# A change to a kernel

A Trainium2 kernel in raw Bass. Each change is traced through the code before it is run; then its result is given, and at the end why.

## The inputs

The reference program's inputs, by name, type and shape:

~~~text
L0_attn_x: float32 [2, 4096, 512]
L0_attn_Wk: float32 [512, 512]
L0_attn_Wr: float32 [512, 512]
L0_attn_Wo: float32 [512, 512]
L0_attn_time_decay: float32 [512]
L0_attn_time_first: float32 [512]
L0_ffn_gamma1: float32 [512]
L0_ffn_Wq: float32 [512, 512]
L0_ffn_bq: float32 [512]
L0_ffn_Wdown: float32 [512, 64]
L0_ffn_bdown: float32 [64]
L0_ffn_Wup: float32 [64, 1024]
L0_ffn_bup: float32 [1024]
L0_ffn_Wo: float32 [512, 512]
L0_ffn_bo: float32 [512]
L0_ffn_gamma2: float32 [512]
L0_ffn_Wg: float32 [512, 8]
L0_ffn_bg: float32 [8]
L0_ffn_We: float32 [8, 512, 512]
~~~

## The kernel

This version passes the check below. Parts that the changes do not touch are left out, as marked.

~~~python
from contextlib import ExitStack
import numpy as np
import concourse.bass as bass
from concourse import mybir
P = 128
B, L, C = 2, 4096, 512
T = 256
SUB = T // P
NT = B * L // T
CB = C // P
H, HD = 16, 32
LAT = 64
E = 8
G = 32
NJ = T // G
HF = CB // 2
F = H // CB
XS = 2048.0
NEG_INF = -1e38
ZMAX = 87.0
LN_EPS, RMS_EPS = 1e-5, 1e-6
SCAN_ROWS = 3 * HD + NJ
ALU = mybir.AluOpType
ACT = mybir.ActivationFunctionType
AX = mybir.AxisListType.X
F32, F16, I32 = mybir.dt.float32, mybir.dt.float16, mybir.dt.int32
RMAX = bass.bass_isa.ReduceOp.max
class Tile:
    def __init__(self, n, par, chunk):
        self.n, self.par, self.chunk = n, par, chunk
    def back(self, d):
        if isinstance(self.n, int) and self.n < d:
            return None
        return Tile(self.n - d, (self.par - d) % 2, None)
class Steps:
    def __init__(self, sem, unit=1, **counts):
        self.sem, self.unit, self.first, self.total = sem, unit, {}, 0
        for step, count in counts.items():
            self.first[step] = (self.total, count)
            self.total += count
    def done(self, tile, step, k=-1):
        first, count = self.first[step]
        assert k < count
        k = k % count
        return self.sem, tile.n * (self.total * self.unit) + (first + k + 1) * self.unit
BIG = ["k", "r", "o1", "q", "o2"] + [f"e{e}" for e in range(E)]
FIRST = ["k", "r", "o1", "q", "o2", "d", "g", "u"]
TURNED = ("k", "r", "o1")
IX = {name: n for n, name in enumerate(FIRST)}
BQ, BD, BU = 8, 9, 10
O_, C_, Q_, K_ = 8, 9, 10, 11
E0 = 12
IX |= {f"e{e}": E0 + e for e in range(E)}
NW = E0 + E
GAMMA_OF = {"q": 0, "d": 0, "g": 1} | {f"e{e}": 1 for e in range(E)}
SPLITS = [(name, b) for name in BIG[:5] for b in range(CB)] + [("d", b) for b in range(CB)] \
    + [("g", b) for b in range(CB)] + [("u", 0)] + [(name, b) for name in BIG[5:] for b in range(CB)]
def splits_in(i, k):
    if i == 0:
        small = {12: SPLITS[20:24], 13: SPLITS[24:28], 14: SPLITS[28:29]}
        return SPLITS[8 + k:9 + k] if k < 12 else small.get(k, [])
    return SPLITS[29 + 2 * k:31 + 2 * k]
def split_done(name, b=-1):
    return max(n for n, (x, c) in enumerate(SPLITS) if x == name and (b < 0 or c == b)) + 1
ATT_USES = ([("T", 0), ("T", 1), ("D", 0), ("Q", 0), ("Q", 1), ("K", 0), ("K", 1), ("V", 0), ("V", 1),
             ] + [("M", k) for k in range(8)] + [("S", 0)]
            + [x for k in range(7) for x in (("S", k + 1), ("PV", k))] + [("PV", 7)]
            + [("O", 0), ("O", 1), ("T2", 0), ("T2", 1), ("G", 0)])
ATT_RING = 4
ATT_BANK = {use: n % ATT_RING for n, use in enumerate(ATT_USES)}
def att_before(use):
    n = ATT_USES.index(use)
    for m in range(n - 1, -1, -1):
        if ATT_BANK[ATT_USES[m]] == ATT_BANK[use]:
            return ATT_USES[m], False
    for m in range(len(ATT_USES) - 1, -1, -1):
        if ATT_BANK[ATT_USES[m]] == ATT_BANK[use]:
            return ATT_USES[m], True
ORDER = [
    ("moe_acc", 0), ("att_stats", 0), ("moe_gate", 0), ("mix_turn", 0), ("att_norm", 0), ("moe", 0),
    ("moe", 1), ("att_rest", 0), ("att_turn", 0), ("mix_k", 0), ("att_latent", 0), ("att_q", 0),
    ("att_up", 0), ("mix_v", 0), ("mix_decay", 0), ("moe", 2), ("mix_exp", 0),
    ("mix_sum", 0), ("att_vt", 0), ("moe", 3), ("mix_rec", 0), ("mix_rec", 1), ("mix_scan", 0), ("moe", 4),
    ("att_max", 0), ("att_max", 1), ("moe", 5), ("att_max", 2), ("att_max", 3), ("att_m", 0), ("mix_num", 0),
    ("moe", 6), ("mix_gate", 0), ("moe", 7), ("mix_split", 0), ("mix_decay", 1), ("att_scores", 0),
    ("att_scores", 1), ("moe", 8), ("mix_exp", 1), ("att_probs", 0), ("att_scores", 2), ("att_probs", 1),
    ("mix_sum", 1), ("mix_rec", 2), ("pre_load", 0), ("att_scores", 3), ("moe", 9), ("att_probs", 2),
    ("att_scores", 4), ("att_probs", 3), ("att_scores", 5), ("moe", 10), ("att_probs", 4), ("mix_rec", 3),
    ("att_scores", 6), ("mix_scan", 1), ("att_probs", 5), ("att_scores", 7), ("moe", 11), ("att_probs", 6),
    ("att_probs", 7), ("att_back", 0), ("moe", 12), ("moe", 13), ("mix_num", 1), ("mix_gate", 1),
    ("att_project", 0), ("att_square", 0), ("att_norm2", 0), ("pre_stats", 0), ("mix_split", 1), ("moe", 14),
    ("moe", 15), ("att_turn2", 0), ("moe_store", 0), ("pre_norm", 0), ("mix_project", 0), ("att_gate", 0),
]
def build(nc, x, wk, wr, wo1, decay, first, gamma1, wq, bq, wdown, bdown, wup, bup, wo2, bo, gamma2,
          wg, bg, we, ident_in, kmask_in, qmask_in, out):
    with ExitStack() as ctx:
        def sb(name, shape, dt=F32):
            return ctx.enter_context(nc.sbuf_tensor(name, shape, dt))
        def sem(name):
            return ctx.enter_context(nc.semaphore(name))
        ctx.enter_context(nc.allow_non_contiguous_dma(reason="short columns of constants"))
        bank = [ctx.enter_context(nc.psum_tensor(f"bank{n}", [P, 512], F32)) for n in range(8)]
        moe_bank, mix_bank, att_bank = bank[0:2], bank[2:4], bank[4:8]
        w16 = {name: sb(f"w_{name}", [P, 2, CB, C], F16) for name in BIG}
        w16["d"] = sb("w_d", [P, 2, CB, 2 * LAT], F16)
        w16["g"] = sb("w_g", [P, 2, CB, E], F16)
        w16["u"] = sb("w_u", [P, 2, 2 * C], F16)
        ident = sb("ident", [P, P])
        wcol, ucol = sb("wcol", [P, CB]), sb("ucol", [P, CB])
        gam = sb("gam", [P, 2, CB])
        bqcol, bkcol, bvcol, bdcol = sb("bqcol", [P, CB]), sb("bkcol", [P, CB]), sb("bvcol", [P, CB]), sb("bdcol", [P, 1])
        bqs, bks, bds = sb("bqs", [P, CB]), sb("bks", [P, CB]), sb("bds", [P, 1])
        bo_row, bg_row = sb("bo_row", [P, C]), sb("bg_row", [P, SUB, E])
        mx = sb("mx", [P, NW, CB])
        bound, pw2, inv = sb("bound", [P, NW + 4]), sb("pw2", [P, NW]), sb("inv", [P, NW])
        scl = sb("scl", [P, NW, CB])
        col = sb("col", [P, 24])
        ee = sb("ee", [P, SUB, E])
        half4 = sb("half4", [P, 2, SUB])
        half = half4[:, 0, :]
        eps_ln, eps_rms, idle = sb("eps_ln", [P, SUB]), sb("eps_rms", [P, SUB]), sb("idle", [P, 1])
        ones4 = sb("ones4", [P, CB])
        names = ["k", "v", "o", "o_hi", "c", "q", "kk", "vv", "soft", "ot_hi", "x2", "g", "t0", "t1", "t2", "t3", "t4"]
        colof = {name: col[:, n:n + 1] for n, name in enumerate(names)}
        xk = sb("xk", [P, 1024])
        xk_rows = xk[:, :].rearrange("p (s c) -> p s c", s=SUB)
        k32 = xk[:, :].rearrange("p (b t) -> p b t", b=CB)
        v32 = sb("v32", [P, CB, T])
        xo16 = sb("xo16", [P, 2, CB, T], F16)
        wkv = sb("wkv", [P, 3, HF, T + 1])
        e1, e2, ev, zz = (sb(n, [P, HF, T]) for n in ("e1", "e2", "ev", "zz"))
        carry = [sb(f"carry{b}", [P, 3, CB]) for b in range(B)]
        st1, mv1 = sb("st1", [P, SUB, 6]), sb("mv1", [P, SUB, 2])
        ve1, rs1, nb1 = sb("ve1", [P, SUB]), sb("rs1", [P, SUB]), sb("nb1", [P, SUB])
        x1 = [sb(f"x1_{n}", [P, SUB, C]) for n in range(2)]
        x2 = sb("x2", [P, SUB, C])
        hrow = sb("hrow", [P, SUB * C])
        h_rows = hrow[:, :].rearrange("p (s c) -> p s c", s=SUB)
        on = hrow[:, :].rearrange("p (g d) -> p g d", d=HD)
        ht = sb("ht", [P, 1024])
        ht16 = ht[:, :].bitcast(F16).rearrange("p (l b t) -> p l b t", l=2, b=CB)
        ot32 = ht[:, :].rearrange("p (b t) -> p b t", b=CB)
        c32, c16 = sb("c32", [P, T]), sb("c16", [P, T], F16)
        t32 = sb("t32", [P, 2, T])
        qo16 = sb("qo16", [P, 2, CB, T], F16)
        k16 = sb("k16", [P, 2, CB, T], F16)
        va32 = ht[:, :].rearrange("p (g b j) -> p g b j", g=G, b=CB)
        vp = sb("vp", [P, G, HD + 1])
        qs, ks = sb("qs", [P, G, F, CB * NJ], F16), sb("ks", [P, G, F, CB * NJ], F16)
        pr = sb("pr", [P, 2, 4 * P])
        mcol, mturn, m16 = sb("mcol", [P, G]), sb("mturn", [P, CB * NJ]), sb("m16", [P, 2, CB * NJ], F16)
        rden = sb("rden", [P, G])
        st2, mv2 = sb("st2", [P, SUB, 6]), sb("mv2", [P, SUB, 2])
        var2, rs2, nb2 = sb("var2", [P, 2, SUB]), sb("rs2", [P, 2, SUB]), sb("nb2", [P, 2, SUB])
        ve3, rs3 = sb("ve3", [P, SUB]), sb("rs3", [P, SUB])
        msq = sb("msq", [P, SUB])
        gl, gmx, gsum = sb("gl", [P, SUB, E]), sb("gmx", [P, SUB]), sb("gsum", [P, SUB])
        gates = sb("gates", [P, SUB, E])
        h2t = sb("h2t", [P, 2, CB, T], F16)
        acc = sb("acc", [P, SUB, C])
        def grouped(split16, half_):
            return split16[:, half_, :, :].rearrange("p b t -> p (b t)").rearrange("p (g b j) -> p g b j", g=G, b=CB)
        def as_f32(flat):
            return flat.bitcast(F32).rearrange("p (b c) -> p b c", c=C)
        home = {"k": [as_f32(qs[:, :, :, :].rearrange("p g f x -> p (g f x)"))],
                "r": [as_f32(ks[:, :, :, :].rearrange("p g f x -> p (g f x)"))]}
        for name, after in zip(BIG[2:], BIG[3:]):
            home[name] = [as_f32(w16[after][:, :, :, :].rearrange("p l b c -> p (l b c)"))]
        home[BIG[-1]] = [as_f32(h2t[:, :, :, :].rearrange("p l b t -> p (l b t)")), acc[:, :, :]]
        d32 = hrow[:, 0:512].rearrange("p (b c) -> p b c", b=CB)
        g32 = hrow[:, 512:512 + CB * E].rearrange("p (b c) -> p b c", b=CB)
        u32 = x2[:, :, :].rearrange("p s c -> p (s c)")
        def f32_block(name, b):
            if name in ("d", "g"):
                return (d32 if name == "d" else g32)[:, b, :]
            if name == "u":
                return u32
            parts = home[name]
            size = CB // len(parts)
            return parts[b // size][:, b % size, :]
        def w16_block(name, half_, b):
            return w16["u"][:, half_, :] if name == "u" else w16[name][:, half_, b, :]
        def turned(n):
            return bank[n % 2][:, :]
        const_in, smalls_in = sem("const_in"), sem("smalls_in")
        weight_in = {name: sem(f"weight_in_{name}") for name in BIG}
        masks_in = sem("masks_in")
        set_dve, set_act, set_pool = sem("set_dve"), sem("set_act"), sem("set_pool")
        hi_done, lo_done, turn_done = sem("hi_done"), sem("lo_done"), sem("turn_done")
        x_in = Steps(sem("x_in"), 16, x=1)
        res_in = Steps(sem("res_in"), 16, x=1)
        stack_in = Steps(sem("stack_in"), 16, qk=24)
        m_in = Steps(sem("m_in"), 16, m=2 * F)
        stored = Steps(sem("stored"), 16, out=1)
        mix_pe = Steps(sem("mix_pe"), T=2, K=2, V=2, O=2)
        mix_act = Steps(sem("mix_act"), x_hi=2, k=2, v=2, r_0=1, e1_0=2, e2_0=1, th_0=1, o_hi_0=1,
                        r_1=1, e1_1=2, e2_1=1, th_1=1, o_hi_1=1)
        wkv_steps = ("carry", 1), ("pp", 2), ("z", 2), ("zc", 1), ("b", 2), ("rec", 2), ("ev", 1), ("a", 2), ("keep", 1), ("bv", 1), \
            ("num", 1), ("frac", 1), ("y", 1), ("gated", 1), ("o_lo", 1)
        wkv_pool = ("d1", 1), ("d2", 1), ("den", 1)
        pre_dve = Steps(sem("pre_dve"), stats=2, idle=1, aggr=2, shift=1)
        pre_act = Steps(sem("pre_act"), norm=2)
        pre_pool = Steps(sem("pre_pool"), eps=1, rstd=1)
        mix_dve = Steps(sem("mix_dve"), x_lo=2,
                        **{f"{s}_{h}": c for h in (0, 1) for s, c in wkv_steps}, x1=2)
        mix_pool = Steps(sem("mix_pool"), **{f"{s}_{h}": c for h in (0, 1) for s, c in wkv_pool})
        att_pe = Steps(sem("att_pe"), **{f"{n}{k}": 1 for n, k in ATT_USES})
        att_act = Steps(sem("att_act"), h=2, xn=2, h_hi=2, c=2, q=8, k=8, v=4, ex=8, ot_hi=2, sq=2,
                        h2=2, h2_hi=2)
        att_dve = Steps(sem("att_dve"), stats=2, idle=1, aggr=2, var=2, shift=2, h_lo=2, c_lo=1,
                        vt=1, smax=8, m_turn=1, m_hi=1, m_lo=1, norm=16, ot=1, ot_lo=2, x2=2, h2_lo=2)
        gate_dve = Steps(sem("gate_dve"), gl=1, gmax=1, gsub=1, gsum=1, grec=1, gmul=1, gates=1)
        gate_act = Steps(sem("gate_act"), ge=1)
        att_pool = Steps(sem("att_pool"), rstd=1, xb=2, q_lo=4, k_lo=4, rms=2)
        acc_pool = Steps(sem("acc_pool"), acc=2)
        moe_pe = Steps(sem("moe_pe"), u=2 * E)
        moe_dve = Steps(sem("moe_dve"), u=2 * E)
        def mix_reader(use, k):
            return {"T": (mix_dve, "x_lo", k), "K": (mix_act, "k", k), "V": (mix_act, "v", k),
                    "O": (mix_dve, "x1", k)}[use]
        def att_reader(use, k):
            return {"T": (att_dve, "h_lo", k), "D": (att_act, "c", 0), "Q": (att_act, "q", 4 * k + 2),
                    "K": (att_act, "k", 4 * k + 2), "V": (att_act, "v", 2 * k + 1),
                    "M": (att_dve, "smax", k), "S": (att_act, "ex", k), "PV": (att_dve, "norm", 2 * k + 1),
                    "O": (att_dve, "x2", k), "T2": (att_dve, "h2_lo", k),
                    "G": (gate_dve, "gl", 0)}[use]
        def pipeline(eng, steps, split=None, between=None):
            def iteration(i, par, chunk):
                flat = isinstance(i, int)
                tiles = {}
                if not flat or i + 1 < NT:
                    tiles["pre"] = Tile(i + 1, 1 - par, chunk + par)
                if not flat or i < NT:
                    tiles["mix"] = Tile(i, par, chunk)
                if not flat or 1 <= i <= NT:
                    tiles["att"] = Tile(i - 1, 1 - par, None)
                if not flat or 2 <= i:
                    tiles["moe"] = Tile(i - 2, par, chunk - 1)
                for name, k in ORDER:
                    stage_name = name.split("_")[0]
                    if split and name == "moe" and flat and i < 2:
                        split(i, k)
                    if name in steps and stage_name in tiles:
                        steps[name](tiles[stage_name], k)
            for name, k in ORDER:
                if name in steps and name.startswith("pre"):
                    steps[name](Tile(0, 0, 0), k)
            if between:
                between()
            for i in range(4):
                iteration(i, i % 2, i // 2)
            with eng.Fori(0, (NT - 6) // 2) as pair:
                for par in range(2):
                    iteration(pair * 2 + (4 + par), par, pair + 2)
            for i in range(NT - 2, NT + 2):
                iteration(i, i % 2, i // 2)
        weight_dram = {"k": wk, "r": wr, "o1": wo1, "q": wq, "o2": wo2}
        weight_dram |= {f"e{e}": we[e] for e in range(E)}
        block = ctx.enter_context(nc.Block())
        def rows(dram, tile):
            view = dram[tile.par].rearrange("(n s p) c -> n p s c", s=SUB, p=P)
            if isinstance(tile.chunk, int):
                return view[tile.chunk]
            return view[bass.ds(tile.chunk, 1)].rearrange("n p s c -> (n p) s c")
        @block.sync
        def _(sp):
            def load_weight(name):
                view = weight_dram[name].rearrange("(b p) c -> p b c", p=P)
                b = 0
                for part in home[name]:
                    sp.dma_start(part, view[:, b:b + part.shape[1], :]).then_inc(weight_in[name], 16)
                    b += part.shape[1]
            for name in FIRST[:5]:
                load_weight(name)
            sp.dma_start(ident[:, :], ident_in).then_inc(const_in, 16)
            for tile_, dram in ((wcol, decay), (ucol, first), (gam[:, 0, :], gamma1), (gam[:, 1, :], gamma2), (bqcol, bq)):
                sp.dma_start(tile_[:, :], dram.rearrange("(b p) -> p b", p=P)).then_inc(const_in, 16)
            bup_v = bup.rearrange("(b f k d) -> k f d b", f=4, k=2, d=HD)
            for f in range(4):
                sp.dma_start(bkcol[f * HD:(f + 1) * HD, :], bup_v[0, f]).then_inc(const_in, 16)
                sp.dma_start(bvcol[f * HD:(f + 1) * HD, :], bup_v[1, f]).then_inc(const_in, 16)
            for n in range(2):
                sp.dma_start(bdcol[n * LAT:(n + 1) * LAT, :], bdown.rearrange("(p a) -> p a", a=1)).then_inc(const_in, 16)
            sp.dma_start(bo_row[:, :], bo.partition_broadcast(P)).then_inc(const_in, 16)
            for s in range(SUB):
                sp.dma_start(bg_row[:, s, :], bg.partition_broadcast(P)).then_inc(const_in, 16)
            for n in range(2):
                sp.dma_start(d32[:, :, n * LAT:(n + 1) * LAT], wdown.rearrange("(b p) c -> p b c", p=P)).then_inc(smalls_in, 16)
                for k in range(2):
                    sp.dma_start(u32[n * LAT:(n + 1) * LAT, k * C:(k + 1) * C].rearrange("p (g d) -> p g d", g=H),
                                 wup.rearrange("l (g k d) -> k l g d", g=H, k=2)[k]).then_inc(smalls_in, 16)
            sp.dma_start(g32, wg.rearrange("(b p) c -> p b c", p=P)).then_inc(smalls_in, 16)
            def rest():
                for e in range(E):
                    load_weight(f"e{e}")
                sp.wait_ge(lo_done, split_done("r"))
                sp.dma_start(ks[3 * HD:SCAN_ROWS + 2, :, :, :], kmask_in.rearrange("a (g f x) -> a g f x", f=F, g=G)).then_inc(masks_in, 16)
                sp.dma_start(qs[3 * HD:SCAN_ROWS, :, :, :], qmask_in.rearrange("a (g f x) -> a g f x", f=F, g=G)).then_inc(masks_in, 16)
            def pre_load(t, _):
                if t.back(1):
                    sp.wait_ge(*mix_dve.done(t.back(1), "z_1"))
                    sp.wait_ge(*mix_pool.done(t.back(1), "d2_1"))
                sp.dma_start(xk_rows, rows(x, t)).then_inc(x_in.sem, 16)
            def mix_k(t, _):
                if t.back(2):
                    sp.wait_ge(*acc_pool.done(t.back(2), "acc"))
                sp.dma_start(x1[t.par][:, :, :], rows(x, t)).then_inc(res_in.sem, 16)
            def att_up(t, _):
                for src, dst, name, first in ((qo16, qs, "q", (0, 1)), (k16, ks, "k", (0, 2))):
                    rest = 3 - sum(first)
                    for f in range(4):
                        for n in first:
                            if f == 0 and n == 0:
                                sp.wait_ge(*att_act.done(t, name))
                            sp.dma_start(dst[n * HD:(n + 1) * HD, :, f, :],
                                         grouped(src, 0)[f * HD:(f + 1) * HD].rearrange("p g b j -> p g (b j)")).then_inc(stack_in.sem, 16)
                    sp.wait_ge(*att_pool.done(t, f"{name}_lo"))
                    for f in range(4):
                        sp.dma_start(dst[rest * HD:(rest + 1) * HD, :, f, :],
                                     grouped(src, 1)[f * HD:(f + 1) * HD].rearrange("p g b j -> p g (b j)")).then_inc(stack_in.sem, 16)
            def att_m(t, _):
                for l, step in enumerate(("m_hi", "m_lo")):
                    sp.wait_ge(*att_dve.done(t, step))
                    for f in range(F):
                        sp.dma_start(qs[SCAN_ROWS + l:SCAN_ROWS + l + 1, :, f, :], m16[f * G:(f + 1) * G, l, :]).then_inc(m_in.sem, 16)
            def moe_store(t, _):
                sp.wait_ge(*moe_dve.done(t, "u"))
                sp.dma_start(rows(out, t), acc[:, :, :]).then_inc(stored.sem, 16)
            pipeline(sp, {"pre_load": pre_load, "mix_k": mix_k, "att_up": att_up, "att_m": att_m,
                          "moe_store": moe_store}, between=rest)
            sp.wait_ge(*stored.done(Tile(NT - 1, 1, 0), "out"))
        @block.gpsimd
        def _(pool):
            pool.memset(half4[:, :, :], -0.5).then_inc(set_pool, 1)
            pool.memset(eps_ln[:, :], LN_EPS).then_inc(set_pool, 1)
            pool.memset(eps_rms[:, :], RMS_EPS).then_inc(set_pool, 1)
            pool.wait_ge(set_dve, MAXES)
            pool.partition_all_reduce(bound[:, 0:E0], bound[:, 0:E0], P, RMAX).then_inc(set_pool, 1)
            def split(i, k):
                if (i, k) == (0, 15):
                    pool.wait_ge(set_dve, EXPERT_MAXES)
                    pool.partition_all_reduce(bound[:, E0:NW], bound[:, E0:NW], P, RMAX).then_inc(set_pool, 1)
            def pre_stats(t, _):
                pool.wait_ge(*pre_dve.done(t, "aggr"))
                nc.gpsimd.tensor_tensor(ve1[:, :], mv1[:, :, 1], eps_ln[:, :], ALU.add).then_inc(pre_pool.sem, 1)
                pool.wait_ge(*pre_pool.done(t, "eps"))
                nc.gpsimd.tensor_tensor(rs1[:, :], ve1[:, :], half, ALU.pow).then_inc(pre_pool.sem, 1)
            def mix_decay(t, h):
                pool.wait_ge(*mix_dve.done(t, f"pp_{h}"))
                nc.gpsimd.tensor_tensor(e1[:, :, :], wkv[:, 0, :, 0:T], wkv[:, 0, :, 1:T + 1], ALU.subtract).then_inc(mix_pool.sem, 1)
                nc.gpsimd.tensor_tensor(e2[:, :, :], k32[:, HF * h:HF * h + HF, :], wkv[:, 0, :, 1:T + 1], ALU.subtract)\
                    .then_inc(mix_pool.sem, 1)
            def mix_sum(t, h):
                pool.wait_ge(*mix_dve.done(t, f"b_{h}"))
                pool.wait_ge(*mix_act.done(t, f"r_{h}"))
                nc.gpsimd.tensor_tensor(zz[:, :, :], wkv[:, 2, :, 0:T], zz[:, :, :], ALU.add).then_inc(mix_pool.sem, 1)
            def att_stats(t, _):
                pool.wait_ge(*att_dve.done(t, "var"))
                nc.gpsimd.tensor_tensor(rs2[:, :, :], var2[:, :, :], half4[:, :, :], ALU.pow).then_inc(att_pool.sem, 1)
            def att_rest(t, _):
                for s in range(SUB):
                    pool.wait_ge(*att_act.done(t, "xn", s))
                    nc.gpsimd.tensor_tensor(x2[:, s, :], x2[:, s, :], bo_row[:, :], ALU.add).then_inc(att_pool.sem, 1)
            def lo_half(t, step, dst):
                for b in range(CB):
                    pool.wait_ge(*att_act.done(t, step, 2 * b + 1))
                    nc.gpsimd.tensor_tensor(grouped(dst, 1)[:, :, b, :], t32[:, b % 2, :].rearrange("p (g j) -> p g j", g=G),
                                            grouped(dst, 0)[:, :, b, :], ALU.subtract).then_inc(att_pool.sem, 1)
            def att_q(t, _):
                lo_half(t, "q", qo16)
            def att_up(t, _):
                lo_half(t, "k", k16)
            def att_square(t, _):
                pool.wait_ge(*att_act.done(t, "sq"))
                nc.gpsimd.tensor_tensor(ve3[:, :], msq[:, :], eps_rms[:, :], ALU.add).then_inc(att_pool.sem, 1)
                pool.wait_ge(*att_pool.done(t, "rms", 0))
                nc.gpsimd.tensor_tensor(rs3[:, :], ve3[:, :], half, ALU.pow).then_inc(att_pool.sem, 1)
            def moe_acc(t, _):
                if t.back(1):
                    pool.wait_ge(*stored.done(t.back(1), "out"))
                else:
                    pool.wait_ge(lo_done, len(SPLITS))
                for s in range(SUB):
                    nc.gpsimd.tensor_tensor(acc[:, s, :], x1[t.par][:, s, :], x2[:, s, :], ALU.add).then_inc(acc_pool.sem, 1)
            pipeline(pool, {"pre_stats": pre_stats, "mix_decay": mix_decay, "mix_sum": mix_sum, "att_stats": att_stats,
                            "att_rest": att_rest, "att_q": att_q, "att_up": att_up, "att_square": att_square,
                            "moe_acc": moe_acc}, split)
        @block.scalar
        def _(act):
            act.wait_ge(const_in, 16 * CONSTS)
            nc.scalar.activation(wcol[:, :], wcol[:, :], ACT.Exp).then_inc(set_act, 1)
            def split_block(n):
                name, b = SPLITS[n]
                if name in BIG:
                    act.wait_ge(weight_in[name], 16 * len(home[name]))
                    before = BIG.index(name) - 1
                    if before >= 2 and b == 0:
                        act.wait_ge(lo_done, split_done(BIG[before]))
                if name in TURNED:
                    act.wait_ge(turn_done, n + 1)
                nc.scalar.activation(w16_block(name, 0, b), turned(n) if name in TURNED else f32_block(name, b), ACT.Copy,
                                     scale=scl[:, IX[name], b:b + 1]).then_inc(hi_done, 1)
            def split(i, k):
                for name, b in splits_in(i, k):
                    if (name, b) == ("e0", 0):
                        act.wait_ge(set_dve, SET_DVE)
                    split_block(SPLITS.index((name, b)))
            act.wait_ge(set_dve, SCALES)
            for n in range(2 * CB):
                split_block(n)
            def pre_norm(t, _):
                act.wait_ge(*pre_dve.done(t, "shift"))
                for s in range(SUB):
                    nc.scalar.activation(xk_rows[:, s, :], xk_rows[:, s, :], ACT.Identity, bias=nb1[:, s:s + 1], scale=rs1[:, s:s + 1])\
                        .then_inc(pre_act.sem, 1)
            def mix_turn(t, _):
                for b in range(2):
                    act.wait_ge(*mix_pe.done(t, "T", b))
                    if b == 0 and t.back(1):
                        act.wait_ge(*mix_pe.done(t.back(1), "O"))
                    nc.scalar.activation(xo16[:, 0, 2 * b:2 * b + 2, :], mix_bank[b][:, :], ACT.Copy, scale=XS)\
                        .then_inc(mix_act.sem, 1)
            def mix_k(t, _):
                for b in range(2):
                    act.wait_ge(*mix_pe.done(t, "K", b))
                    nc.scalar.activation(k32[:, 2 * b:2 * b + 2, :], mix_bank[b][:, :], ACT.Copy, scale=colof["k"])\
                        .then_inc(mix_act.sem, 1)
            def mix_v(t, _):
                for b in range(2):
                    act.wait_ge(*mix_pe.done(t, "V", b))
                    nc.scalar.activation(v32[:, 2 * b:2 * b + 2, :], mix_bank[b][:, :], ACT.Copy, scale=colof["v"])\
                        .then_inc(mix_act.sem, 1)
# ... lines 433 to 441 left out
            def mix_num(t, h):
                act.wait_ge(*mix_dve.done(t, f"a_{h}"))
                nc.scalar.activation(e1[:, :, :], v32[:, HF * h:HF * h + HF, :], ACT.Tanh, scale=0.5).then_inc(mix_act.sem, 1)
            def mix_split(t, h):
                act.wait_ge(*mix_dve.done(t, f"gated_{h}"))
                nc.scalar.activation(xo16[:, 0, HF * h:HF * h + HF, :], e2[:, :, :], ACT.Copy, scale=colof["o_hi"])\
                    .then_inc(mix_act.sem, 1)
            def att_norm(t, _):
                act.wait_ge(*att_dve.done(t, "shift"))
                if t.back(1):
                    act.wait_ge(*att_pe.done(t.back(1), "T21"))
                for s in range(SUB):
                    nc.scalar.activation(h_rows[:, s, :], x1[t.par][:, s, :], ACT.Identity, bias=nb2[:, 1, s:s + 1], scale=rs2[:, 1, s:s + 1])\
                        .then_inc(att_act.sem, 1)
            def att_rest(t, _):
                if t.back(1):
                    act.wait_ge(*acc_pool.done(t.back(1), "acc"))
                for s in range(SUB):
                    nc.scalar.activation(x2[:, s, :], x1[t.par][:, s, :], ACT.Identity, bias=nb2[:, 0, s:s + 1], scale=rs2[:, 0, s:s + 1])\
                        .then_inc(att_act.sem, 1)
            def att_turn(t, _):
                for b in range(2):
                    act.wait_ge(*att_pe.done(t, f"T{b}"))
                    nc.scalar.activation(ht16[:, 0, 2 * b:2 * b + 2, :], att_bank[ATT_BANK["T", b]][:, :], ACT.Copy, scale=XS)\
                        .then_inc(att_act.sem, 1)
            def att_latent(t, _):
                act.wait_ge(*att_pe.done(t, "D0"))
                nc.scalar.activation(c32[:, :], att_bank[ATT_BANK["D", 0]][:, 0:T], ACT.Identity, bias=bds[:, 0:1], scale=colof["c"])\
                    .then_inc(att_act.sem, 1)
                act.wait_ge(*att_act.done(t, "c", 0))
                nc.scalar.activation(c16[:, :], c32[:, :], ACT.Copy).then_inc(att_act.sem, 1)
            def att_q(t, _):
                heads(t, "Q", "q", qo16, colof["q"], bqs, "q_lo", None)
            def heads(t, use, step, dst, scale, bias, lo, before):
                for b in range(CB):
                    act.wait_ge(*att_pe.done(t, f"{use}{b // 2}"))
                    if b >= 2:
                        act.wait_ge(*att_pool.done(t, lo, b - 2))
                    elif before:
                        act.wait_ge(*att_pool.done(t, before, b + 2))
                    nc.scalar.activation(t32[:, b % 2, :], att_bank[ATT_BANK[use, b // 2]][:, (b % 2) * T:(b % 2) * T + T],
                                         ACT.Identity, bias=bias[:, b:b + 1], scale=scale).then_inc(att_act.sem, 1)
# ... lines 484 to 486 left out
            def att_up(t, _):
                heads(t, "K", "k", k16, colof["kk"], bks, "k_lo", "q_lo")
                if t.back(1):
                    act.wait_ge(*att_dve.done(t.back(1), "ot_lo"))
# ... lines 491 to 495 left out
            def att_scores(t, k):
                act.wait_ge(*att_pe.done(t, f"S{k}"))
                if k >= 2:
                    act.wait_ge(*att_pe.done(t, f"PV{k - 2}"))
                nc.scalar.activation(pr[:, k % 2, :], att_bank[ATT_BANK["S", k]][:, :], ACT.Exp, scale=colof["soft"])\
                    .then_inc(att_act.sem, 1)
            def att_back(t, _):
                act.wait_ge(*att_dve.done(t, "ot"))
                for h in range(2):
                    nc.scalar.activation(qo16[:, 0, HF * h:HF * h + HF, :], ot32[:, HF * h:HF * h + HF, :], ACT.Copy, scale=colof["ot_hi"])\
                        .then_inc(att_act.sem, 1)
            def att_square(t, _):
                for s in range(SUB):
                    act.wait_ge(*att_dve.done(t, "x2", s))
                    nc.scalar.activation(h_rows[:, s, :], x2[:, s, :], ACT.Square, scale=float(C) ** -0.5,
                                         accum_out=msq[:, s:s + 1]).then_inc(att_act.sem, 1)
            def att_norm2(t, _):
                act.wait_ge(*att_pool.done(t, "rms"))
                for s in range(SUB):
                    nc.scalar.activation(h_rows[:, s, :], x2[:, s, :], ACT.Copy, scale=rs3[:, s:s + 1]).then_inc(att_act.sem, 1)
# ... lines 516 to 524 left out
            def moe_gate(t, _):
                act.wait_ge(*gate_dve.done(t, "gsub"))
                nc.scalar.activation(gl[:, :, :], gl[:, :, :], ACT.Exp).then_inc(gate_act.sem, 1)
            pipeline(act, {"pre_norm": pre_norm, "att_norm": att_norm, "att_rest": att_rest, "att_norm2": att_norm2, "mix_turn": mix_turn, "mix_k": mix_k, "mix_v": mix_v, "mix_exp": mix_exp,
                           "mix_num": mix_num, "mix_split": mix_split, "att_turn": att_turn,
                           "att_latent": att_latent, "att_q": att_q, "att_up": att_up,
                           "att_scores": att_scores, "att_back": att_back, "att_square": att_square,
                           "att_turn2": att_turn2, "moe_gate": moe_gate}, split)
        @block.vector
        def _(dve):
            count = [0]
            def link(ins):
                count[0] += 1
                ins.then_inc(set_dve, 1)
                dve.wait_ge(set_dve, count[0])
            def mark(ins):
                count[0] += 1
                ins.then_inc(set_dve, 1)
            V = nc.vector
# ... lines 544 to 551 left out
            def largest(name):
                dve.wait_ge(weight_in[name], 16 * len(home[name]))
                b = 0
                for part in home[name]:
                    mark(V.tensor_reduce(mx[:, IX[name], b:b + part.shape[1]], part, AX, ALU.max, apply_absolute_value=True))
                    b += part.shape[1]
            def largest_with_gamma(names):
                for name in names:
                    if name in GAMMA_OF:
                        mark(V.tensor_tensor(mx[:, IX[name], :], mx[:, IX[name], :], gam[:, GAMMA_OF[name], :], ALU.mult))
# ... lines 562 to 578 left out
            def bcol(n):
                return bound[:, n:n + 1]
# ... lines 581 to 588 left out
            def powers(lo_, hi_):
                link(V.tensor_scalar(pw2[:, lo_:hi_].bitcast(I32), pw2[:, lo_:hi_].bitcast(I32), 0x7F800000, None, ALU.bitwise_and))
                link(V.reciprocal(inv[:, lo_:hi_], pw2[:, lo_:hi_]))
            powers(0, E0)
            def p(n):
                n = IX[n] if isinstance(n, str) else n
                return pw2[:, n:n + 1]
            def i_(n):
                return inv[:, n:n + 1]
            def scale_weights(names):
                for name in names:
                    mark(V.tensor_scalar(scl[:, IX[name], :], ones4[:, :], i_(IX[name]), 2.0 ** 14, ALU.mult, ALU.mult))
                dve.wait_ge(set_dve, count[0])
                for name in names:
                    if name in GAMMA_OF:
                        mark(V.tensor_tensor(scl[:, IX[name], :], scl[:, IX[name], :], gam[:, GAMMA_OF[name], :], ALU.mult))
            scale_weights(FIRST)
            def product(dst, a, b, factor):
                mark(V.tensor_scalar(dst, a, b, factor, ALU.mult, ALU.mult))
            def times(dst, a, factor):
                mark(V.tensor_scalar(dst, a, factor, None, ALU.mult))
# ... lines 610 to 617 left out
            product(colof["soft"], p(Q_), p(K_), 2.0 ** -22 * float(HD) ** -0.5)
            times(colof["ot_hi"], i_(K_), 2.0 ** 14)
            product(colof["x2"], p(K_), p("o2"), 2.0 ** -28)
            times(colof["g"], p("g"), 2.0 ** -25)
# ... lines 622 to 632 left out
            def split_block(n):
                name, b = SPLITS[n]
                dve.wait_ge(hi_done, n + 1)
                V.scalar_tensor_tensor(out=w16_block(name, 1, b), in0=turned(n) if name in TURNED else f32_block(name, b),
                                       scalar=scl[:, IX[name], b:b + 1], in1=w16_block(name, 0, b),
                                       op0=ALU.mult, op1=ALU.subtract).then_inc(lo_done, 1)
# ... lines 639 to 660 left out
            def lo(out_, in_, scale, hi):
                return V.scalar_tensor_tensor(out=out_, in0=in_, scalar=scale, in1=hi, op0=ALU.mult, op1=ALU.subtract)
            def pre_stats(t, _):
                dve.wait_ge(*x_in.done(t, "x"))
                for s in range(SUB):
                    V.bn_stats(st1[:, s, :], xk_rows[:, s, :]).then_inc(pre_dve.sem, 1)
                dve.wait_ge(*pre_dve.done(t, "stats"))
                V.memset(idle[:, :], 0.0).then_inc(pre_dve.sem, 1)
                for s in range(SUB):
                    V.bn_aggr(mv1[:, s, :], st1[:, s, :]).then_inc(pre_dve.sem, 1)
            def pre_norm(t, _):
                dve.wait_ge(*pre_pool.done(t, "rstd"))
                V.scalar_tensor_tensor(out=nb1[:, :], in0=mv1[:, :, 0], scalar=-1.0, in1=rs1[:, :], op0=ALU.mult, op1=ALU.mult)\
                    .then_inc(pre_dve.sem, 1)
            def mix_turn(t, _):
                for b in range(2):
                    dve.wait_ge(*mix_act.done(t, "x_hi", b))
                    lo(xo16[:, 1, 2 * b:2 * b + 2, :], mix_bank[b][:, :], XS, xo16[:, 0, 2 * b:2 * b + 2, :]).then_inc(mix_dve.sem, 1)
# ... lines 679 to 691 left out
            def scan(h, n, src):
                for c in range(HF):
                    V.tensor_tensor_scan(wkv[:, n, c, 1:T + 1], e1[:, c, :], src[:, c, :], wkv[:, n, c, 0:1],
                                         ALU.mult, ALU.add).then_inc(mix_dve.sem, 1)
            def mix_sum(t, h):
                dve.wait_ge(*mix_act.done(t, f"e2_{h}"))
                scan(h, 2, e2)
            def mix_scan(t, h):
                dve.wait_ge(*mix_act.done(t, "v", h))
                V.tensor_tensor(ev[:, :, :], e2[:, :, :], v32[:, HF * h:HF * h + HF, :], ALU.mult).then_inc(mix_dve.sem, 1)
                dve.wait_ge(*mix_dve.done(t, f"ev_{h}"))
                scan(h, 1, ev)
            def mix_num(t, h):
                vh = v32[:, HF * h:HF * h + HF, :]
                prev_a, prev_b = wkv[:, 1, :, 0:T], wkv[:, 2, :, 0:T]
                dve.wait_ge(*mix_dve.done(t, f"a_{h}"))
                V.tensor_copy(carry[t.par][:, :, HF * h:HF * h + HF], wkv[:, :, :, T]).then_inc(mix_dve.sem, 1)
                V.tensor_tensor(e2[:, :, :], prev_b, vh, ALU.mult).then_inc(mix_dve.sem, 1)
                dve.wait_ge(*mix_dve.done(t, f"bv_{h}"))
                V.tensor_tensor(e2[:, :, :], prev_a, e2[:, :, :], ALU.subtract).then_inc(mix_dve.sem, 1)
            def mix_rec(t, n):
                h, c = n // HF, n % HF
                dve.wait_ge(*mix_pool.done(t, f"den_{h}"))
                V.reciprocal(zz[:, c, :], zz[:, c, :]).then_inc(mix_dve.sem, 1)
# ... lines 716 to 725 left out
            def mix_split(t, h):
                dve.wait_ge(*mix_act.done(t, f"o_hi_{h}"))
                lo(xo16[:, 1, HF * h:HF * h + HF, :], e2[:, :, :], colof["o_hi"], xo16[:, 0, HF * h:HF * h + HF, :])\
                    .then_inc(mix_dve.sem, 1)
            def mix_project(t, _):
                dve.wait_ge(*res_in.done(t, "x"))
                for s in range(SUB):
                    dve.wait_ge(*mix_pe.done(t, "O", s))
                    V.scalar_tensor_tensor(out=x1[t.par][:, s, :], in0=mix_bank[s][:, :], scalar=colof["o"],
                                           in1=x1[t.par][:, s, :], op0=ALU.mult, op1=ALU.add).then_inc(mix_dve.sem, 1)
# ... lines 736 to 747 left out
            def att_norm(t, _):
                dve.wait_ge(*att_pool.done(t, "rstd"))
                for n in range(2):
                    V.scalar_tensor_tensor(out=nb2[:, n, :], in0=mv2[:, :, 0], scalar=-1.0, in1=rs2[:, n, :], op0=ALU.mult, op1=ALU.mult)\
                        .then_inc(att_dve.sem, 1)
            def att_turn(t, _):
                for b in range(2):
                    dve.wait_ge(*att_act.done(t, "h_hi", b))
                    lo(ht16[:, 1, 2 * b:2 * b + 2, :], att_bank[ATT_BANK["T", b]][:, :], XS, ht16[:, 0, 2 * b:2 * b + 2, :])\
                        .then_inc(att_dve.sem, 1)
            def att_latent(t, _):
                dve.wait_ge(*att_act.done(t, "c"))
                V.tensor_tensor(c16[LAT:2 * LAT, :], c32[LAT:2 * LAT, :], c16[LAT:2 * LAT, :], ALU.subtract).then_inc(att_dve.sem, 1)
            def att_vt(t, _):
                dve.wait_ge(*att_act.done(t, "v"))
                V.transpose(vp[:, :, 0:HD], va32[:, :, :, :].rearrange("p g b j -> p g (b j)")).then_inc(att_dve.sem, 1)
            def att_max(t, n):
                for k in range(2 * n, 2 * n + 2):
                    dve.wait_ge(*att_pe.done(t, f"M{k}"))
                    V.tensor_reduce(mcol[:, 4 * k:4 * k + 4], att_bank[ATT_BANK["M", k]][:, :].rearrange("p (g x) -> p g x", g=4),
                                    AX, ALU.max).then_inc(att_dve.sem, 1)
            def att_m(t, _):
                dve.wait_ge(*att_dve.done(t, "smax"))
                V.transpose(mturn[:, :], mcol[:, :]).then_inc(att_dve.sem, 1)
                dve.wait_ge(*att_dve.done(t, "m_turn"))
                V.tensor_scalar(m16[:, 0, :], mturn[:, :], -2.0 ** -14, None, ALU.mult).then_inc(att_dve.sem, 1)
                dve.wait_ge(*att_dve.done(t, "m_hi"))
                lo(m16[:, 1, :], mturn[:, :], -2.0 ** -14, m16[:, 0, :]).then_inc(att_dve.sem, 1)
            def att_probs(t, k):
                pv = att_bank[ATT_BANK["PV", k]][:, 0:4 * (HD + 1)].rearrange("p (g d) -> p g d", g=4)
                dve.wait_ge(*att_pe.done(t, f"PV{k}"))
                V.reciprocal(rden[:, 4 * k:4 * k + 4], pv[:, :, HD]).then_inc(att_dve.sem, 1)
                dve.wait_ge(*att_dve.done(t, "norm", 2 * k))
                V.tensor_tensor(on[:, 4 * k:4 * k + 4, :], pv[:, :, 0:HD],
                                rden[:, 4 * k:4 * k + 4].unsqueeze(2).to_broadcast([P, 4, HD]), ALU.mult).then_inc(att_dve.sem, 1)
            def att_back(t, _):
                dve.wait_ge(*att_dve.done(t, "norm"))
                V.transpose(ot32.rearrange("p b (g j) -> p g b j", g=G), on[:, :, :].rearrange("p g (b j) -> p g b j", b=CB)).then_inc(att_dve.sem, 1)
                for h in range(2):
                    dve.wait_ge(*att_act.done(t, "ot_hi", h))
                    lo(qo16[:, 1, HF * h:HF * h + HF, :], ot32[:, HF * h:HF * h + HF, :], colof["ot_hi"],
                       qo16[:, 0, HF * h:HF * h + HF, :]).then_inc(att_dve.sem, 1)
            def att_project(t, _):
                for s in range(SUB):
                    dve.wait_ge(*att_pe.done(t, f"O{s}"))
                    dve.wait_ge(*att_pool.done(t, "xb", s))
                    V.scalar_tensor_tensor(out=x2[:, s, :], in0=att_bank[ATT_BANK["O", s]][:, :], scalar=colof["x2"],
                                           in1=x2[:, s, :], op0=ALU.mult, op1=ALU.add).then_inc(att_dve.sem, 1)
            def att_turn2(t, _):
                for b in range(2):
                    dve.wait_ge(*att_act.done(t, "h2_hi", b))
                    lo(h2t[:, 1, 2 * b:2 * b + 2, :], att_bank[ATT_BANK["T2", b]][:, :], XS, h2t[:, 0, 2 * b:2 * b + 2, :])\
                        .then_inc(att_dve.sem, 1)
            def moe_gate(t, _):
                def bcast(a):
                    return a[:, :].unsqueeze(2).to_broadcast([P, SUB, E])
# ... lines 804 to 818 left out
                V.tensor_tensor(gates[:, :, :], gl[:, :, :], ee[:, :, :], ALU.mult).then_inc(gate_dve.sem, 1)
            def moe(t, u):
                e, s = u // SUB, u % SUB
                if u == 0:
# ... lines 823 to 827 left out
                V.scalar_tensor_tensor(out=acc[:, s, :], in0=moe_bank[u % 2][:, :], scalar=gates[:, s, e:e + 1],
                                       in1=acc[:, s, :], op0=ALU.mult, op1=ALU.add).then_inc(moe_dve.sem, 1)
            pipeline(dve, {"pre_stats": pre_stats, "pre_norm": pre_norm, "mix_turn": mix_turn, "mix_decay": mix_decay, "mix_sum": mix_sum, "mix_scan": mix_scan,
                           "mix_num": mix_num, "mix_rec": mix_rec, "mix_gate": mix_gate, "mix_split": mix_split,
                           "mix_project": mix_project, "att_stats": att_stats, "att_norm": att_norm,
                           "att_turn": att_turn, "att_latent": att_latent, "att_vt": att_vt, "att_max": att_max,
                           "att_m": att_m, "att_probs": att_probs, "att_back": att_back,
                           "att_project": att_project, "att_turn2": att_turn2,
                           "moe_gate": moe_gate, "moe": moe}, split)
        @block.tensor
        def _(pe):
            PASSES = ((0, 0), (1, 0), (0, 1))
            def product(dst, blocks):
                last = len(blocks) * len(PASSES) - 1
                n = 0
                for left, right in blocks:
                    for a, b in PASSES:
                        ins = nc.tensor.matmul(dst, left(a), right(b), start=(n == 0), stop=(n == last))
                        n += 1
                return ins
# ... lines 848 to 856 left out
            def split(i, k):
                for name, b in splits_in(i, k):
                    if name in TURNED:
                        split_block(SPLITS.index((name, b)))
# ... lines 861 to 863 left out
            def turn(rows_, banks, steps, sem_, waits):
                for b in range(2):
                    waits(b)
                    for c in range(2):
                        for s in range(SUB):
                            ins = nc.tensor.transpose(banks[b][:, c * T + s * P:c * T + (s + 1) * P],
                                                      rows_[:, s, (2 * b + c) * P:(2 * b + c + 1) * P], ident[:, :])
                    ins.then_inc(sem_, 1)
            def mix_free(t, use, k):
                before = {"T": ("O", True), "K": ("T", False), "V": ("K", False), "O": ("V", False)}[use]
                steps, step, n = mix_reader(before[0], k)
                if not before[1]:
                    pe.wait_ge(*steps.done(t, step, n))
                elif t.back(1):
                    pe.wait_ge(*steps.done(t.back(1), step, n))
            def att_free(t, use, k):
                (before, n), earlier = att_before((use, k))
                steps, step, m = att_reader(before, n)
                if not earlier:
                    pe.wait_ge(*steps.done(t, step, m))
                elif t.back(1):
                    pe.wait_ge(*steps.done(t.back(1), step, m))
            def channel(dst, name, blk, src, width=P):
                return product(dst, [(lambda a, kb=kb: w16[name][:, a, kb, blk * width:(blk + 1) * width],
                                      lambda b, kb=kb: src[:, b, kb, :]) for kb in range(CB)])
            def token(dst, name, s, src):
                return product(dst, [(lambda a, kb=kb: src[:, a, kb, s * P:(s + 1) * P],
                                      lambda b, kb=kb: w16[name][:, b, kb, :]) for kb in range(CB)])
            def mix_turn(t, _):
                pe.wait_ge(*pre_act.done(t, "norm"))
                turn(xk_rows, mix_bank, mix_pe, mix_pe.sem, lambda b: mix_free(t, "T", b))
            def mix_in(t, use, name):
                for b in range(2):
                    mix_free(t, use, b)
                    for c in range(2):
                        ins = channel(mix_bank[b][:, c * T:(c + 1) * T], name, 2 * b + c, xo16)
                    ins.then_inc(mix_pe.sem, 1)
            def mix_k(t, _):
                pe.wait_ge(*mix_dve.done(t, "x_lo"))
                if not t.back(1):
                    pe.wait_ge(lo_done, split_done("r"))
                mix_in(t, "K", "k")
            def mix_v(t, _):
                mix_in(t, "V", "r")
            def mix_project(t, _):
                pe.wait_ge(*mix_dve.done(t, "o_lo_1"))
                if not t.back(1):
                    pe.wait_ge(lo_done, split_done("o1"))
                for s in range(SUB):
                    mix_free(t, "O", s)
                    token(mix_bank[s][:, :], "o1", s, xo16).then_inc(mix_pe.sem, 1)
            def att_turn(t, _):
                pe.wait_ge(*att_act.done(t, "h"))
                turn(h_rows, [att_bank[ATT_BANK["T", b]] for b in range(2)], att_pe, att_pe.sem, lambda b: att_free(t, "T", b))
            def att_latent(t, _):
                pe.wait_ge(*att_dve.done(t, "h_lo"))
                if not t.back(1):
                    pe.wait_ge(lo_done, split_done("u"))
                att_free(t, "D", 0)
                channel(att_bank[ATT_BANK["D", 0]][:, 0:T], "d", 0, ht16).then_inc(att_pe.sem, 1)
            def att_q(t, _):
                for b in range(2):
                    att_free(t, "Q", b)
                    for c in range(2):
                        ins = channel(att_bank[ATT_BANK["Q", b]][:, c * T:(c + 1) * T], "q", 2 * b + c, ht16)
                    ins.then_inc(att_pe.sem, 1)
# ... lines 930 to 940 left out
            def group(stacked, n_rows, g):
                return stacked[0:n_rows, g, :, :].rearrange("p f x -> p (f x)")
# ... lines 943 to 961 left out
            def att_probs(t, k):
                if k == 0:
                    pe.wait_ge(*att_dve.done(t, "vt"))
                att_free(t, "PV", k)
                pe.wait_ge(*att_act.done(t, "ex", k))
                for n in range(4):
                    ins = nc.tensor.matmul(att_bank[ATT_BANK["PV", k]][:, n * (HD + 1):(n + 1) * (HD + 1)],
                                           pr[:, k % 2, n * P:(n + 1) * P], vp[:, 4 * k + n, :], start=True, stop=True)
                ins.then_inc(att_pe.sem, 1)
            def att_project(t, _):
                pe.wait_ge(*att_dve.done(t, "ot_lo"))
                for s in range(SUB):
                    att_free(t, "O", s)
                    token(att_bank[ATT_BANK["O", s]][:, :], "o2", s, qo16).then_inc(att_pe.sem, 1)
            def att_turn2(t, _):
                pe.wait_ge(*att_act.done(t, "h2"))
                turn(h_rows, [att_bank[ATT_BANK["T2", b]] for b in range(2)], att_pe, att_pe.sem, lambda b: att_free(t, "T2", b))
            def att_gate(t, _):
                pe.wait_ge(*att_dve.done(t, "h2_lo"))
                att_free(t, "G", 0)
                for s in range(SUB):
                    ins = token(att_bank[ATT_BANK["G", 0]][:, s * E:(s + 1) * E], "g", s, h2t)
                ins.then_inc(att_pe.sem, 1)
            def moe(t, u):
                if u >= 2:
                    pe.wait_ge(*moe_dve.done(t, "u", u - 2))
                elif t.back(1):
                    pe.wait_ge(*moe_dve.done(t.back(1), "u", 2 * E - 2 + u))
                elif u == 0:
                    pe.wait_ge(lo_done, len(SPLITS))
                token(moe_bank[u % 2][:, :], f"e{u // SUB}", u % SUB, h2t).then_inc(moe_pe.sem, 1)
            pipeline(pe, {"mix_turn": mix_turn, "mix_k": mix_k, "mix_v": mix_v, "mix_project": mix_project,
                          "att_turn": att_turn, "att_latent": att_latent, "att_q": att_q, "att_up": att_up, "att_max": att_max, "att_scores": att_scores, "att_probs": att_probs,
                          "att_project": att_project, "att_turn2": att_turn2,
                          "att_gate": att_gate, "moe": moe}, split)
CONSTS = 1 + 5 + 8 + 2 + 1 + SUB
MAX_DONE = 7
MAXES = MAX_DONE + 5 + 7 + 3 + 1
SCALES = MAXES + 10 + 8 + 3 + 12 + 3 + 4 + 1
EXPERT_MAXES = SCALES + E + 1 + E + 1
SET_DVE = EXPERT_MAXES + 3 + 2 * E + SUB
def masks():
    j = np.arange(H * T) % NJ
    same = (j[None, :] == np.arange(NJ)[:, None]).astype(np.float16)
    km = same * np.float16(2.0 ** 15)
    qm = (1 - same) * np.float16(-65504.0)
    km = np.concatenate([km, np.full((2, H * T), 2.0 ** 14, np.float16)])
    return np.ascontiguousarray(km), np.ascontiguousarray(qm)
_INS = ["attn_x", "attn_Wk", "attn_Wr", "attn_Wo", "attn_time_decay", "attn_time_first", "ffn_gamma1",
        "ffn_Wq", "ffn_bq", "ffn_Wdown", "ffn_bdown", "ffn_Wup", "ffn_bup", "ffn_Wo", "ffn_bo",
        "ffn_gamma2", "ffn_Wg", "ffn_bg", "ffn_We"]
def kernel(**inputs):
# ... lines 1014 to 1019 left out
    args = [nc.dram_tensor(n, a.shape, mybir.dt.from_np(a.dtype), kind="ExternalInput").ap() for n, a in arrays.items()]
    out = nc.dram_tensor("result", (B, L, C), F32, kind="ExternalOutput").ap()
# ... lines 1022 to 1025 left out
~~~

## The check

Each version is built for the chip and then run in the instruction-level simulator with its race detector on. The run must end, and the outputs must be finite and agree with the reference within bounds. A version can fail by a data race, a semaphore race, a deadlock, NaN or inf, wrong values, a read of memory that it has not written, or a refusal by the build. The simulator fills memory that was never written with NaN and refuses most reads of bytes that still belong to an earlier tile.

## Change 1, to the kernel above

~~~diff
--- before.py
+++ after.py
@@ -78,9 +78,9 @@
             return ATT_USES[m], True
 ORDER = [
     ("moe_acc", 0), ("att_stats", 0), ("moe_gate", 0), ("mix_turn", 0), ("att_norm", 0), ("moe", 0),
-    ("moe", 1), ("att_rest", 0), ("att_turn", 0), ("mix_k", 0), ("att_latent", 0), ("att_q", 0),
+    ("moe", 1), ("att_turn", 0), ("mix_k", 0), ("att_latent", 0), ("att_q", 0),
     ("att_up", 0), ("mix_v", 0), ("mix_decay", 0), ("moe", 2), ("mix_exp", 0),
-    ("mix_sum", 0), ("att_vt", 0), ("moe", 3), ("mix_rec", 0), ("mix_rec", 1), ("mix_scan", 0), ("moe", 4),
+    ("mix_sum", 0), ("att_vt", 0), ("att_rest", 0), ("moe", 3), ("mix_rec", 0), ("mix_rec", 1), ("mix_scan", 0), ("moe", 4),
     ("att_max", 0), ("att_max", 1), ("moe", 5), ("att_max", 2), ("att_max", 3), ("att_m", 0), ("mix_num", 0),
     ("moe", 6), ("mix_gate", 0), ("moe", 7), ("mix_split", 0), ("mix_decay", 1), ("att_scores", 0),
     ("att_scores", 1), ("moe", 8), ("mix_exp", 1), ("att_probs", 0), ("att_scores", 2), ("att_probs", 1),
@@ -205,13 +205,13 @@
                         **{f"{s}_{h}": c for h in (0, 1) for s, c in wkv_steps}, x1=2)
         mix_pool = Steps(sem("mix_pool"), **{f"{s}_{h}": c for h in (0, 1) for s, c in wkv_pool})
         att_pe = Steps(sem("att_pe"), **{f"{n}{k}": 1 for n, k in ATT_USES})
-        att_act = Steps(sem("att_act"), h=2, xn=2, h_hi=2, c=2, q=8, k=8, v=4, ex=8, ot_hi=2, sq=2,
+        att_act = Steps(sem("att_act"), h=2, h_hi=2, c=2, q=8, k=8, v=4, xn=2, ex=8, ot_hi=2, sq=2,
                         h2=2, h2_hi=2)
         att_dve = Steps(sem("att_dve"), stats=2, idle=1, aggr=2, var=2, shift=2, h_lo=2, c_lo=1,
                         vt=1, smax=8, m_turn=1, m_hi=1, m_lo=1, norm=16, ot=1, ot_lo=2, x2=2, h2_lo=2)
         gate_dve = Steps(sem("gate_dve"), gl=1, gmax=1, gsub=1, gsum=1, grec=1, gmul=1, gates=1)
         gate_act = Steps(sem("gate_act"), ge=1)
-        att_pool = Steps(sem("att_pool"), rstd=1, xb=2, q_lo=4, k_lo=4, rms=2)
+        att_pool = Steps(sem("att_pool"), rstd=1, q_lo=4, k_lo=4, xb=2, rms=2)
         acc_pool = Steps(sem("acc_pool"), acc=2)
         moe_pe = Steps(sem("moe_pe"), u=2 * E)
         moe_dve = Steps(sem("moe_dve"), u=2 * E)
~~~

### Trace

1. Inventory.
- ORDER: `("att_rest", 0)` leaves its place before `att_turn` and goes after `("att_vt", 0)`, before `("moe", 3)`. It touches x1, x2, nb2, rs2, bo_row, and the semaphores att_act, att_pool and acc_pool.
- `att_act`: `xn=2` moves from after h to after v.
- `att_pool`: `xb=2` moves from after rstd to after k_lo.
- No buffer, bank, shape or operand is altered.

2. Do the att_act thresholds still match issue order? ScalarE issues in ORDER: att_norm (h), att_turn (h_hi), att_latent (c), att_q (q), att_up (k, v), att_rest (xn), att_scores (ex). The v evacuations stand in lines partly left out of att_up. The printed `dve.wait_ge(*att_act.done(t, "v"))` sits in att_vt, and att_vt now precedes att_rest. New values for tile 0 are h 1..2, h_hi 3..4, c 5..6, q 7..14, k 15..22, v 23..26, xn 27..28, ex 29..36. The total is 2+2+2+8+8+4+2+8+2+2+2+2 = 44, as before. For tile 1, xn ends at 44+28 = 72; for tile 31, at 1364+28 = 1392. The counts agree.

3. att_pool: Pool issues att_stats (1), att_q (2..5), att_up (6..9), att_rest (10..11), att_square (12..13), for a total of 13. mix_decay and mix_sum in between increment mix_pool only. Relative waits such as `att_pool.done(t, lo, b - 2)` are computed from the same table: q_lo 0 becomes 2, the first att_q increment. `xb` s=0 becomes 10, matching the first add. This closes.

4. Can a cycle form? ScalarE att_rest waits on `acc_pool.done(t.back(1), "acc")`. In iteration i that is tile i-2, from moe_acc, first in ORDER. Pool's moe_acc waits only for the store of the tile before it, or at i=2 for lo_done. Pool att_rest waits for xn, which ScalarE issues after mix_exp 0. The ScalarE mix_exp lines are left out, but Pool's mix_sum 0, which also comes earlier, already waits for `r_0` from there. DVE's only consumer of xb is att_project, far later. SP waits for q_lo and k_lo, which now arrive without xn. There is no backward edge in ORDER.

5. Which protection travelled with the moved acc_pool wait? Stages now ahead of it on ScalarE are att_turn, mix_k, att_latent, att_q, att_up, mix_v and mix_exp. moe_acc reads x1[i-2 parity] and x2 and writes acc. The printed stages write ht16, k32, c32, c16, t32, qo16, k16 and v32, none of which moe_acc reads. The wait still stands directly before the x2 write.

6. Could Pool att_q have relied on the xn wait to protect qo16 half 1, which PE read for O of the previous tile? Pool waits for `att_act.done(t, step, 2*b+1)`. ScalarE reached that only after `att_pe.done(t, "Q0")`, and TensorE matmuls complete in program order, so the previous O products are finished. xn was not the guard.

7. The read of nb2 and rs2 by att_rest is later now. Who overwrites them? rs2 is rewritten by Pool att_stats of tile t+1. Pool has by then passed `pool.wait_ge(*att_act.done(t, "xn", s))` for both s, so both ScalarE reads are complete. nb2 is rewritten by DVE after `att_pool.done(t+1, "rstd")`, which follows that same Pool instruction. Their values for tile t were already awaited through `shift` in att_norm, with both slots counted.

8. Is x1[t.par] still intact? In iteration i, SP mix_k and DVE mix_project write parity i, while att_rest reads parity i-1. Tile t+2 is loaded there only after `acc_pool.done(t.back(2), "acc")`, which comes after Pool passed xn of t. The later read is ordered.

9. x2 as `u32`: split u is entry 28, taken at (0, 14). Tile 0's att_rest runs in iteration 1, after ScalarE awaited DVE's shift, which DVE issues after its part of the split. Between ScalarE and Pool, `xn` s orders the in-place add. Between Pool and DVE, `att_pool.done(t, "xb", s)` orders att_project. No other printed stage between the old and new places reads x2.

10. Edge trips: at i=1, back(1) of tile 0 is None, so there is no wait. At i=2 the acc of tile 0 is awaited. At i=NT the mix stages drop out, while att_rest and moe_acc both remain. In the Fori loop tile.n is symbolic and the same formula applies.

11. Weighing: both tables follow the move exactly, and every lost implicit order has a printed guard. The riskiest access is the late read of rs2 and nb2 against tile t+1, closed by Pool's own xn wait. Left-out lines of att_up, heads, att_stats and mix_exp remain a small doubt. The forecast is that the version passes.

Verdict before the run: it passes the check (chance of passing: 94 in 100).

### Result

The version passed the check. It also gave the right result on a Trainium2 chip.

## Why change 1 passed

A near version deadlocked:

~~~text
DeadlockException: Deadlock detected!
simulate(): machine quiescent with 62 timeline(s) still parked — deadlock:
  core 0 I-102: parked on SemWait { wait: SyncWait { sync_type: semaphore, id: 135, ant_name: Some("att_act"), wait_mode: sem_ge_imm, wait_value: Some(14), wait_reg: None }, receive_overhead_ns: 0 }
  core 0 I-1215: parked on SemWait { wait: SyncWait { sync_type: semaphore, id: 139, ant_name: Some("att_pool"), wait_mode: sem_ge_imm, wait_value: Some(4), wait_reg: None }, receive_overhead_ns: 8 }
[cut]
~~~

From that version to this one:

~~~diff
--- before.py
+++ after.py
@@ -212,5 +212,5 @@
         gate_dve = Steps(sem("gate_dve"), gl=1, gmax=1, gsub=1, gsum=1, grec=1, gmul=1, gates=1)
         gate_act = Steps(sem("gate_act"), ge=1)
-        att_pool = Steps(sem("att_pool"), rstd=1, xb=2, q_lo=4, k_lo=4, rms=2)
+        att_pool = Steps(sem("att_pool"), rstd=1, q_lo=4, k_lo=4, xb=2, rms=2)
         acc_pool = Steps(sem("acc_pool"), acc=2)
         moe_pe = Steps(sem("moe_pe"), u=2 * E)
~~~

`Steps.done` turns a named step into a count that depends on its place in the table, so moving `("att_rest", 0)` in `ORDER` is safe only if both tables move with it.

On Pool the increments now run rstd, q_lo, k_lo, xb, rms. With `q_lo=4, k_lo=4, xb=2`, q_lo 0 is 2, the count Pool reaches at its first att_q subtraction.

The near version kept `rstd=1, xb=2, q_lo=4, k_lo=4`, so q_lo 0 meant 1+2+1 = 4. ScalarE in `heads` waits for it at b=2 (`act.wait_ge(*att_pool.done(t, lo, b - 2))`). Pool needs only att_act 8 and 10 for b=0 and b=1. It then stands at 3, and for b=2 waits for att_act 12, which ScalarE cannot reach.

The message's att_pool wait of 4 is likely that ScalarE wait. The att_act wait of 14 is q complete for tile 0, likely SP's `sp.wait_ge(*att_act.done(t, name))`. The message names no engines and is cut.

The rule comes from the kernel's code. For the data, acc_pool's wait still stands directly before the x2 write. Pool's xn wait protects the later reads of rs2 and nb2.

The trace in hindsight. Step 3 decided it: it checked Pool's issue order against the new att_pool table and found q_lo 0 at 2, the very count the near version got wrong. Step 2 did the same for att_act, total 44, q at 7 to 14. Steps 5, 7 and 8 closed the buffers with printed waits. Steps 2 and 4 leaned partly on left-out lines of att_up, heads and mix_exp, and step 9 on DVE's left-out split. The clean run settles the simulator side of those doubts, and the separate chip run gave the right result.

To carry over. When a stage moves in an issue order whose semaphore thresholds come from position in a table, check for every engine that increments in that stage that its table lists the steps in the new issue order, and work out the first wait that crosses the moved step.
